# A change to a kernel

A Trainium2 kernel in raw Bass. Each change is traced through the code before it is run; then its result is given, and at the end why.

## The inputs

From the reference program:

~~~python
kernel_name = 'mk_decoder_preln_d1_seqx_r4_7399e6'
~~~

The reference program's inputs, by name, type and shape:

~~~text
x: float32 [4, 512, 1024]
ctx_1024: float32 [4, 1601, 256]
mask_SxS2_ff0: float32 [512, 1601]
L0_attn_wq: float32 [1024, 1024]
L0_attn_wk: float32 [1024, 1024]
L0_attn_wv: float32 [1024, 1024]
L0_attn_wo: float32 [1024, 1024]
L0_ffn_Wq: float32 [64, 1024]
L0_ffn_Wr: float32 [48, 64]
L0_ffn_aux_keys: float32 [256, 64]
L0_ffn_aux_values: float32 [256, 1024]
L0_ffn_Wvd: float32 [64, 1024]
L0_ffn_Wvu: float32 [1024, 64]
L0_ffn_Wu1: float32 [256, 1024]
L0_ffn_bu1: float32 [256]
L0_ffn_Wu2: float32 [1, 256]
L0_ffn_bu2: float32 [1]
L0_ffn_gate_w1: float32 []
L0_ffn_gate_bias: float32 []
L0_ffn_log_rel: float32 [256]
~~~

## The kernel

This version passes the check below. Parts that the changes do not touch are left out, as marked.

~~~python
from contextlib import ExitStack
import concourse.bass as bass
from concourse import mybir
from concourse.alu_op_type import AluOpType as ALU
F32 = mybir.dt.float32
F32R = mybir.dt.float32r
ACT = mybir.ActivationFunctionType
AX = mybir.AxisListType
P = 128
B, S, C = 4, 512, 1024
H, D = 32, 32
G = 8
R = H // G
TOK = B * S
NT = TOK // P
QT = S // P
CC = C // P
KEYS = 1601
KP = 1608
KC = (KP + P - 1) // P
KLAST = KP - (KC - 1) * P
# ... lines 22 to 24 left out
ITS = B * G
# ... lines 26 to 40 left out
def semaphores(nc, keep, stage, names):
    return [keep.enter_context(nc.semaphore(f"{stage}_{n}")) for n in names.split()]
def stage_a(nc, keep, passed, x, wqkvT, rope, ident_d, qk_hi, qk_lo, v_dram):
# ... lines 44 to 75 left out
    with k.ctx:
        ident = k.sb("ident", [P, P])
# ... lines 78 to 97 left out
        T = k.ps("T", [P, 2, 4, P])
# ... lines 99 to 101 left out
        def _(sp):
# ... lines 103 to 131 left out
            sp.dma_start(ident[:, :], ident_d).then_inc(const_in, 16)
# ... lines 133 to 175 left out
        def _(act):
            def split_w(J):
                for p in range(PARTS):
                    act.wait_ge(w_in[p], (J + 1) * 16)
                    wait(act, mm_done, (J - 1) * HT)
                    nc.scalar.activation(WH[:, J % 2, p * PC:(p + 1) * PC, :], wraw[:, p * PC:(p + 1) * PC, :],
                                         ACT.Copy).then_inc(whi_ready, 1)
            def xhi(u):
# ... lines 184 to 186 left out
                nc.scalar.activation(XH[:, :, (u % HT) * P:(u % HT + 1) * P], Tx[:, :, :],
                                     ACT.Copy).then_inc(xhi_ready, 1)
            def shi(r):
                act.wait_ge(rt_ready, r + 1)
                wait(act, st_out[r % 2], r // 2 * 32)
                nc.scalar.activation(st_hi[:, r % 2, :, :], T[:, r % 2, :, :], ACT.Copy).then_inc(shi_ready, 1)
# ... lines 193 to 323 left out
def wait(eng, sem, value):
    if not isinstance(value, int) or value > 0:
        eng.wait_ge(sem, value)
# ... lines 327 to 329 left out
    for it in (0, 1):
# ... lines 331 to 334 left out
    for it in (last - 1, last):
        body(it, it % 2)
def stage_b(nc, keep, passed, ident_d, causal_d, qk_hi, qk_lo, v_dram, ao_hi, ao_lo):
    NB = R * QT
    LAG = 4
    AHEAD = LAG + 1
    RING = 8
# ... lines 342 to 355 left out
    def evac_done(eng, count):
        it, n = count
        wait(eng, ev_act, it * len(ON_ACT) + sum(m < n for m in ON_ACT))
        wait(eng, ev_dve, it * (NB - len(ON_ACT)) + sum(m < n for m in range(NB) if m not in ON_ACT))
    with k.ctx:
        ident = k.sb("ident", [P, P])
# ... lines 362 to 365 left out
        prob = k.sb("prob", [P, RING, S])
        PT = k.sb("PT", [P, 2, R, QT, S])
# ... lines 368 to 376 left out
        T = k.ps("T", [P, 4, S])
        O = k.ps("O", [P, S])
        block = k.ctx.enter_context(nc.Block())
        last_it = ITS - 1
# ... lines 381 to 394 left out
        def _(sp):
            def load(it, s):
                wait(sp, sc_done, (it - 1) * NB)
                for buf, kq, order in ((Q, 0, (qk_hi, qk_hi, qk_lo, qk_lo)), (K, 1, (qk_hi, qk_lo, qk_hi, qk_lo))):
                    for r, src in enumerate(order):
                        sp.dma_start(buf[32 * r:32 * r + 32, s, :, :].bitcast(F32),
                                     src[bass.ds(kq * B * C + it * P, P), :]
                                     .rearrange("(j p) t -> p j t", p=D)).then_inc(in_q[s], 16)
# ... lines 403 to 405 left out
            def store(it, s):
                for ready, buf, dst in ((aoh_ready, aoh, ao_hi), (aol_ready, aol, ao_lo)):
                    sp.wait_ge(ready, it + 1)
                    sp.dma_start(dst[bass.ds(it * P, P), :], buf[:, s, :].bitcast(F32)).then_inc(out_q[s], 16)
# ... lines 410 to 414 left out
            sp.dma_start(ident[:, :], ident_d).then_inc(const_in, 16)
# ... lines 416 to 423 left out
        def _(pool):
            def body(it, s):
# ... lines 426 to 428 left out
                nc.gpsimd.tensor_copy(rexp[:, :, :, :], rinv[:, s, :].rearrange("p (j q) -> p q j", q=QT)
                                      .unsqueeze(3).broadcast_to([P, QT, R, D])).then_inc(rexp_ready, 1)
            pairs(pool, body, last_it)
        @block.tensor
        def _(pe):
            def scores(it, n, s):
                j, qt = n // QT, n % QT
                if n == 0:
                    pe.wait_ge(in_q[s], (turn(it, s) + 1) * 16 * NLOAD)
                i, m = before(it, n, SC_BANK)
                wait(pe, mx_done, i * NB + m + 1)
                cols = max((qt + 1) * P, 256)
                nc.tensor.matmul(SC[:, SC_BANK[n], 0:cols], Q[:, s, j, qt * P:(qt + 1) * P], K[:, s, j, 0:cols],
                                 start=True, stop=True).then_inc(sc_done, 1)
            def transposes(it, n, s):
                pe.wait_ge(ex_done, it * NB + n + 1)
                i, m = before(it, n, T_BANK)
                evac_done(pe, (i, m + 1))
                for c in range(n % QT + 1):
                    last = nc.tensor.transpose(T[:, T_BANK[n], c * P:(c + 1) * P], prob[:, n % RING, c * P:(c + 1) * P],
                                               ident[:, :])
                last.then_inc(tr_done, 1)
            def values(it, c, s):
                if c == 0:
                    pe.wait_ge(v_in[s], (turn(it, s) + 1) * 16)
                    evac_done(pe, (it + 1, 0))
                    wait(pe, ao_ready, it)
                for j in range(R):
                    last = nc.tensor.matmul(O[32 * j:32 * j + 32, c * P:S], V[:, s, c, 32 * j:32 * j + 32],
                                            PT[:, s, j, c, c * P:S], start=c == 0, stop=c == QT - 1)
                if c == QT - 1:
                    last.then_inc(pv_done, 1)
            def spread(it):
                pe.wait_ge(rexp_ready, it + 1)
                pe.wait_ge(osb_ready, it + 1)
                for qt in range(QT):
                    last = nc.tensor.transpose(O[:, qt * P:(qt + 1) * P],
                                               rexp[:, qt, :, :].rearrange("p j d -> p (j d)"), ident[:, :])
                last.then_inc(rb_ready, 1)
            def behind(it, n, s):
                if n in VALUES_AT:
                    values(it - 1, VALUES_AT[n], 1 - s)
                if n == SPREAD_AT:
                    spread(it - 1)
            def body(it, s):
                for n in range(NB):
                    ahead = shifted(it, n, s, AHEAD)
                    if ahead:
                        scores(*ahead)
                    transposes(it, n, s)
                    if not (isinstance(it, int) and it == 0):
                        behind(it, n, s)
            pe.wait_ge(const_in, 32)
            for n in range(AHEAD):
                scores(0, n, 0)
            pairs(pe, body, last_it)
# ... lines 485 to 487 left out
        def _(act):
            def exponent(it, n, s):
                act.wait_ge(mx_done, it * NB + n + 1)
                row = prob[:, n % RING, 0:(n % QT + 1) * P]
                nc.scalar.activation(row, row, ACT.Exp,
                                     bias=nmax[:, s, n:n + 1], scale=-1.0,
                                     accum_out=rsum[:, s, n:n + 1]).then_inc(ex_done, 1)
            def evac(it, n, s):
                j, qt = n // QT, n % QT
                if n == ON_ACT[0]:
                    wait(act, pv_done, it - 1)
                act.wait_ge(tr_done, it * NB + n + 1)
                nc.scalar.activation(PT[:, s, j, 0:qt + 1, qt * P:(qt + 1) * P],
                                     T[:, T_BANK[n], 0:(qt + 1) * P].rearrange("p (c t) -> p c t", t=P),
                                     ACT.Copy).then_inc(ev_act, 1)
            def copy_out(it):
                act.wait_ge(pv_done, it + 1)
                wait(act, ao_ready, it)
                nc.scalar.activation(osb[:, :], O[:, :], ACT.Copy).then_inc(osb_ready, 1)
            def split(it, s):
                act.wait_ge(ao_ready, it + 1)
                wait(act, out_q[s], turn(it, s) * 32)
                nc.scalar.activation(aoh[:, s, :], ao[:, :], ACT.Copy).then_inc(aoh_ready, 1)
            def behind(it, n, s):
                old = shifted(it, n, s, -LAG)
                if old and old[1] in ON_ACT and inside(old[0]):
                    evac(*old)
                if n == OUT_AT and inside(it - 1):
                    copy_out(it - 1)
                if n == SPLIT_AT and inside(it - 2):
                    split(it - 2, s)
            def body(it, s):
                for n in range(NB):
                    exponent(it, n, s)
                    behind(it, n, s)
            pairs(act, body, last_it)
# ... lines 524 to 527 left out
        def _(dve):
            def maxima(it, n, s):
                qt = n % QT
                cols = (qt + 1) * P
                dve.wait_ge(sc_done, it * NB + n + 1)
                wait(dve, tr_done, it * NB + n - RING + 1)
                apart(dve, passed["dve"])
                nc.vector.tensor_tensor_reduce(out=prob[:, n % RING, 0:cols], in0=SC[:, SC_BANK[n], 0:cols],
                                               in1=causal[:, S - cols:S], scale=1.0, scalar=3e38, op0=ALU.add,
                                               op1=ALU.min, accum_out=nmax[:, s, n:n + 1]).then_inc(mx_done, 1)
            def evac(it, n, s):
                j, qt = n // QT, n % QT
                if n == 0:
                    wait(dve, pv_done, it - 1)
                dve.wait_ge(tr_done, it * NB + n + 1)
                nc.vector.tensor_copy(PT[:, s, j, 0:qt + 1, qt * P:(qt + 1) * P],
                                      T[:, T_BANK[n], 0:(qt + 1) * P].rearrange("p (c t) -> p c t", t=P)).then_inc(ev_dve, 1)
# ... lines 545 to 552 left out
            def split(it, s):
                dve.wait_ge(aoh_ready, it + 1)
                nc.vector.tensor_tensor(out=aol[:, s, :], in0=ao[:, :], in1=aoh[:, s, :].bitcast(F32),
                                        op=ALU.subtract).then_inc(aol_ready, 1)
            def behind(it, n, s):
                old = shifted(it, n, s, -LAG)
                if old and old[1] not in ON_ACT and inside(old[0]):
                    evac(*old)
# ... lines 561 to 564 left out
                if n == SPLIT_AT and inside(it - 2):
                    split(it - 2, s)
            def body(it, s):
                for n in range(NB):
                    maxima(it, n, s)
                    behind(it, n, s)
            dve.wait_ge(const_in, 32)
            pairs(dve, body, last_it)
# ... lines 573 to 575 left out
def stage_c(nc, keep, passed, x, woT, ident_d, ao_hi, ao_lo, x1, q2_hi, q2_lo):
# ... lines 577 to 583 left out
    QSCALE = -1.0 / D ** 0.5
    with k.ctx:
        ident = k.sb("ident", [P, P])
# ... lines 587 to 602 left out
        T = k.ps("T", [P, 2, CC, P])
        block = k.ctx.enter_context(nc.Block())
        @block.sync
        def _(sp):
            def load(b, qt):
# ... lines 608 to 611 left out
                for src, dst in ((ao_hi, AH), (ao_lo, AL)):
                    sp.dma_start(dst[:, s, :, :].bitcast(F32),
                                 src[bass.ds(b * C, C), qt * P:(qt + 1) * P]
                                 .rearrange("(c p) t -> p c t", p=P)).then_inc(in_q[s], 16)
                sp.dma_start(xb[:, s, :], x[bass.ds(b * S + qt * P, P), :]).then_inc(in_q[s], 16)
            def store(b, qt):
# ... lines 618 to 620 left out
                sp.dma_start(x1[bass.ds(b * G * S, G * S), :].rearrange("(g q p) c -> q p g c", q=QT, p=P)[qt],
                             res[:, s, :].rearrange("p (g c) -> p g c", g=G)).then_inc(x1_out[s], 16)
                for ready, buf, dst in ((hi_ready, QH, q2_hi), (lo_ready, QL, q2_lo)):
                    sp.wait_ge(ready, n + 1)
                    sp.dma_start(dst[bass.ds(b * C, C), qt * P:(qt + 1) * P].rearrange("(c p) t -> p c t", p=P),
                                 buf[:, s, :, :].bitcast(F32)).then_inc(q_out[s], 16)
            for half in range(2):
                sp.dma_start(wraw[:, half, :, :], woT[:, half * 512:(half + 1) * 512]
                             .rearrange("(c p) n -> p c n", p=P)).then_inc(w_in, 16)
            sp.dma_start(ident[:, :], ident_d).then_inc(const_in, 16)
# ... lines 631 to 653 left out
        def _(act):
            for half in range(2):
                act.wait_ge(w_in, 32)
                nc.scalar.activation(WH[:, half, :, :], wraw[:, half, :, :], ACT.Copy).then_inc(whi_ready, 1)
            with act.Fori(0, B) as b:
                for qt in range(QT):
                    act.wait_ge(xt_ready, b * QT + qt + 1)
                    act.wait_ge(q_out[qt % 2], (b * 2 + qt // 2) * 32)
                    nc.scalar.activation(QH[:, qt % 2, :, :], T[:, qt % 2, :, :], ACT.Copy,
                                         scale=QSCALE).then_inc(hi_ready, 1)
        @block.vector
        def _(dve):
            for half in range(2):
                dve.wait_ge(whi_ready, half + 1)
                nc.vector.tensor_tensor(out=WL[:, half, :, :], in0=wraw[:, half, :, :],
                                        in1=WH[:, half, :, :].bitcast(F32), op=ALU.subtract).then_inc(wlo_ready, 1)
            chain = Chain(dve, chain_s)
            def low(b, qt):
                dve.wait_ge(hi_ready, b * QT + qt + 1)
                nc.vector.scalar_tensor_tensor(out=QL[:, qt % 2, :, :], in0=T[:, qt % 2, :, :], scalar=QSCALE,
                                               in1=QH[:, qt % 2, :, :].bitcast(F32), op0=ALU.mult,
                                               op1=ALU.subtract).then_inc(lo_ready, 1)
            with dve.Fori(0, B) as b:
                chain.base, chain.n = b * 2 * QT, 0
                for qt in range(QT):
# ... lines 679 to 682 left out
                    for half in range(2):
                        cols = slice(half * 512, half * 512 + 512)
                        dve.wait_ge(mm_done, 2 * n + half + 1)
                        nc.vector.tensor_tensor(out=res[:, s, cols], in0=M[:, 2 * s + half, :], in1=xb[:, s, cols],
# ... lines 687 to 700 left out
        def _(pe):
            pe.wait_ge(const_in, 16)
            def rows_t(b, qt):
                pe.wait_ge(xn_ready, b * QT + qt + 1)
                wait(pe, lo_ready, b * QT + qt - 1)
                for c in range(CC):
                    last = nc.tensor.transpose(T[:, qt % 2, c, :], xn[:, c * P:(c + 1) * P], ident[:, :])
                last.then_inc(xt_ready, 1)
            def project(b, qt):
# ... lines 710 to 712 left out
                for half in range(2):
                    for c in range(CC):
                        for q, (a, w) in enumerate(((AH, WH), (AL, WH), (AH, WL))):
                            last = nc.tensor.matmul(M[:, 2 * s + half, :], a[:, s, c, :], w[:, half, c, :],
                                                    start=c == 0 and q == 0, stop=c == CC - 1 and q == 2)
                    last.then_inc(mm_done, 1)
            pe.wait_ge(whi_ready, 2)
            pe.wait_ge(wlo_ready, 2)
            for qt in range(QT):
                project(0, qt)
                if qt:
                    rows_t(0, qt - 1)
            with pe.Fori(1, B) as b:
                for qt in range(QT):
                    project(b, qt)
                    rows_t(b, qt - 1) if qt else rows_t(b - 1, QT - 1)
            rows_t(B - 1, QT - 1)
def stage_d(nc, keep, passed, ident_d, mask_d, ctxT, ctxV, low_rows, q2_hi, q2_lo, x1, x2):
    NB = R * QT
    AHEAD = 3
# ... lines 733 to 745 stand in the diff
    k = Kit(nc, "d")
    (const_in, in0, in1, kraw_in, kraw_hi, k_ready, neg_ready, sc_done, mx_done, ex_done, tr_done, ev_act, ev_dve,
     pv_done, osb_ready, red_ready, rinv_ready, part_ready, sum_ready, out0, out1) = semaphores(
        nc, keep, "d", "const_in in0 in1 kraw_in kraw_hi k_ready neg_ready sc_done mx_done ex_done tr_done ev_act "
        "ev_dve pv_done osb_ready red_ready rinv_ready part_ready sum_ready out0 out1")
    in_q, out_q = [in0, in1], [out0, out1]
    ev = {"act": ev_act, "dve": ev_dve}
    def count(use, it):
        if use == FLUSH:
            return "dve", ITS * TOTAL["dve"] + 1
        i = ORDER.index(use)
        e = USES[i][1]
        return e, it * TOTAL[e] + sum(x == e for _, x in USES[:i + 1])
    def filled(use, it):
        return it * len(USES) + (1 if use == FLUSH else ORDER.index(use) + 1)
    def slot_of(use):
        return 0 if use == FLUSH else ORDER.index(use) % 3
# ... lines 763 to 767 left out
    with k.ctx:
        ident = k.sb("ident", [P, P])
        mask = k.sb("mask", [P, QT, KP])
        lows = k.sb("lows", [P, 1])
        Q = k.sb("Q", [P, 2, R, S], F32R)
        kraw = k.sb("kraw", [P, KP])
        K = k.sb("K", [P, 2, KP], F32R)
        V = k.sb("V", [P, 2, KC, D])
        x1b = k.sb("x1", [P, 2, QT, P])
        res = k.sb("res", [P, 2, QT, P])
        prob = k.sb("prob", [P, RING, KP])
        PT = k.sb("PT", [P, 2, KC, R * P])
        nmax = k.sb("nmax", [P, 2, 2, NB])
        rsum = k.sb("rsum", [P, 2, NB])
        rinv = k.sb("rinv", [P, 2, R])
        osb = k.sb("osb", [P, R * P])
        red = k.sb("red", [P, R, D])
        part = k.sb("part", [P, 2, R, D])
        SC = k.ps("SC", [P, 2, 2, 512])
        T = k.ps("T", [P, 3, 512])
        O = k.ps("O", [P, R * P])
        block = k.ctx.enter_context(nc.Block())
        last_it = ITS - 1
        def turn(it, s):
            return it // 2 if isinstance(it, int) else (it - s) // 2
# ... lines 793 to 798 stand in the diff
                wait(sp, sum_ready, (it - 1) * QT)
                for r, src in enumerate((q2_hi, q2_hi, q2_lo, q2_lo)):
                    sp.dma_start(Q[32 * r:32 * r + 32, s, :, :].bitcast(F32),
                                 src[bass.ds(it * P, P), :].rearrange("(j p) t -> p j t", p=D)).then_inc(in_q[s], 16)
# ... lines 803 to 811 stand in the diff
                             res[:, s, :, :]).then_inc(out_q[s], 16)
            def body(it, s):
                if not (isinstance(it, int) and it == last_it):
                    load(it + 1, 1 - s)
                if not (isinstance(it, int) and it == 0):
                    store(it - 1, 1 - s)
            sp.dma_start(mask[:, :, :], mask_d).then_inc(const_in, 16)
            sp.dma_start(ident[:, :], ident_d).then_inc(const_in, 16)
            sp.dma_start(lows[:, :], low_rows).then_inc(const_in, 16)
            load(0, 0)
            pairs(sp, body, last_it)
            store(last_it, last_it % 2)
            for s in range(2):
                sp.wait_ge(out_q[s], ITS // 2 * 16)
        @block.gpsimd
        def _(pool):
# ... lines 828 to 837 left out
            pairs(pool, body, last_it)
        @block.tensor
        def _(pe):
            def scores(it, n, s, half):
                if n == 0 and half == 0:
                    pe.wait_ge(in_q[s], (turn(it, s) + 1) * 16 * NLOAD)
                    pe.wait_ge(k_ready, it + 1)
                qt, j = n // R, n % R
                wait(pe, mx_done, (it * NB + n) * 2 + half - 1)
                for c in range(2):
                    part_ = half * 2 + c
                    last = nc.tensor.matmul(SC[:, half, c, 0:KQ], Q[:, s, j, qt * P:(qt + 1) * P],
                                            K[:, s, part_ * KQ:(part_ + 1) * KQ], start=True, stop=True)
                last.then_inc(sc_done, 1)
            def bank(use, it):
                u, i = before(use, it)
                e, c = count(u, i)
                wait(pe, ev[e], c)
                return slot_of(use)
            def transposes(it, n, g):
                qt, j = n // R, n % R
                if g == 0:
                    pe.wait_ge(ex_done, it * NB + n + 1)
                b = bank(("full", qt, j, g), it)
                for c in range(4):
                    last = nc.tensor.transpose(T[:, b, c * P:(c + 1) * P],
                                               prob[:, n % RING, (4 * g + c) * P:(4 * g + c + 1) * P], ident[:, :])
                last.then_inc(tr_done, 1)
            def last_chunk(it, qt):
                b = bank(("last", qt), it)
                for j in range(R):
                    last = nc.tensor.transpose(T[0:KLAST, b, j * P:(j + 1) * P],
                                               prob[:, (qt * R + j) % RING, (KC - 1) * P:KP], ident[:, :])
                last.then_inc(tr_done, 1)
            def values(it, qt, s, r):
                if r == 0:
                    for use in (("full", qt, R - 1, 2), ("last", qt)):
                        e, c = count(use, it)
                        wait(pe, ev[e], c)
                    wait(pe, osb_ready, it * QT + qt)
                for c in range(4):
                    tile = slice(32 * c, 32 * c + 32)
                    if r < 3:
                        nc.tensor.matmul(O[tile, :], V[:, s, 4 * r + c, :], PT[:, qt % 2, 4 * r + c, :],
                                         start=r == 0, stop=False)
                    else:
                        cols = slice(c * P, (c + 1) * P)
                        last = nc.tensor.matmul(O[tile, cols], V[0:KLAST, s, KC - 1, :],
                                                PT[0:KLAST, qt % 2, KC - 1, cols], start=False, stop=True)
                if r == 3:
                    last.then_inc(pv_done, 1)
            def way_out(it, qt, at, at_it):
                b = bank(at, at_it)
                pe.wait_ge(osb_ready, it * QT + qt + 1)
                for j in range(R):
                    last = nc.tensor.transpose(T[:, b, j * P:(j + 1) * P], osb[:, j * P:(j + 1) * P], ident[:, :])
                last.then_inc(tr_done, 1)
            def body(it, s):
# ... lines 896 to 925 stand in the diff
                    scores(0, n, 0, half)
            pairs(pe, body, last_it)
            for r in range(4):
                values(last_it, QT - 1, last_it % 2, r)
            way_out(last_it, QT - 1, FLUSH, ITS)
        @block.scalar
        def _(act):
            def exponent(it, n, s):
                act.wait_ge(mx_done, (it * NB + n + 1) * 2)
                nc.scalar.activation(prob[:, n % RING, :], prob[:, n % RING, :], ACT.Exp,
                                     bias=nmax[:, s, 1, n:n + 1], scale=-1.0,
                                     accum_out=rsum[:, s, n:n + 1]).then_inc(ex_done, 1)
            def evac(it, n, g):
                qt, j = n // R, n % R
                use = ("full", qt, j, g)
                if j == 0 and g == 0:
                    wait(act, pv_done, it * QT + qt - 1)
                act.wait_ge(tr_done, filled(use, it))
# ... lines 944 to 949 stand in the diff
                nc.scalar.activation(osb[:, :], O[:, :], ACT.Copy).then_inc(osb_ready, 1)
            def split_keys(it, s):
                act.wait_ge(kraw_in, (it + 1) * 64)
                wait(act, sc_done, (it - 1) * NB * 2)
                nc.scalar.activation(K[:, s, :], kraw[:, :], ACT.Copy).then_inc(kraw_hi, 1)
            def body(it, s):
# ... lines 956 to 969 stand in the diff
            split_keys(0, 0)
            exponent(0, 0, 0)
            pairs(act, body, last_it)
            copy_out(last_it, QT - 1)
        @block.vector
        def _(dve):
            def maxima(it, n, s, half):
                qt = n // R
                m = (it * NB + n) * 2 + half
                dve.wait_ge(sc_done, m + 1)
                if half == 0:
                    unit, j = n // R, n % R
                    u = ("last", unit - 2) if unit >= 2 else ("last", unit + 2)
                    i = it if unit >= 2 else it - 1
                    wait(dve, tr_done, filled(u, i))
                    start = 3e38
                else:
                    dve.wait_ge(mx_done, m)
                    start = nmax[:, s, 0, n:n + 1]
                cols = slice(half * 2 * KQ, (half + 1) * 2 * KQ)
                apart(dve, passed["dve"])
                nc.vector.tensor_tensor_reduce(
                    out=prob[:, n % RING, cols].rearrange("p (c k) -> p c k", k=KQ), in0=SC[:, half, :, 0:KQ],
                    in1=mask[:, qt, cols].rearrange("p (c k) -> p c k", k=KQ), scale=1.0, scalar=start,
                    op0=ALU.add, op1=ALU.min, accum_out=nmax[:, s, half, n:n + 1]).then_inc(mx_done, 1)
            def evac(it, use):
                dve.wait_ge(tr_done, filled(use, it))
                b = slot_of(use)
                if use[0] == "full":
                    _, qt, j, g = use
                    if j == 0:
                        wait(dve, pv_done, it * QT + qt - 1)
                    out = PT[:, qt % 2, 4 * g:4 * g + 4, j * P:(j + 1) * P]
                    src = T[:, b, :].rearrange("p (c t) -> p c t", t=P)
                else:
                    out, src = PT[0:KLAST, use[1] % 2, KC - 1, :], T[0:KLAST, b, :]
                nc.vector.tensor_copy(out, src).then_inc(ev_dve, 1)
            def finish(it, qt, s, use, at_it):
                dve.wait_ge(tr_done, filled(use, at_it))
                n = it * QT + qt
                wait(dve, part_ready, n)
                nc.vector.tensor_reduce(out=red[:, :, :], in_=T[:, slot_of(use), :]
                                        .rearrange("p (j k d) -> p j d k", j=R, k=4), axis=AX.X,
                                        op=ALU.add).then_inc(ev_dve, 1)
                nc.vector.reciprocal(rinv[:, qt % 2, :], rsum[:, s, qt * R:(qt + 1) * R]).then_inc(rinv_ready, 1)
                dve.wait_ge(ev_dve, count(use, at_it)[1])
                dve.wait_ge(rinv_ready, n + 1)
                wait(dve, sum_ready, n - 1)
                nc.vector.tensor_tensor(out=part[:, qt % 2, :, :], in0=red[:, :, :],
                                        in1=rinv[:, qt % 2, :].unsqueeze(2).broadcast_to([P, R, D]),
                                        op=ALU.mult).then_inc(part_ready, 1)
            def split_keys(it, s):
                dve.wait_ge(kraw_hi, it + 1)
                nc.vector.scalar_tensor_tensor(out=K[:, s, :], in0=K[:, s, :].bitcast(F32), scalar=lows[:, :],
                                               in1=kraw[:, :], op0=ALU.mult, op1=ALU.add).then_inc(k_ready, 1)
            def body(it, s):
                last = isinstance(it, int) and it == last_it
# ... lines 1027 to 1048 stand in the diff
            dve.wait_ge(const_in, 48)
            nc.vector.tensor_scalar(out=mask[:, :, :], in0=mask[:, :, :], scalar1=-1.0, scalar2=None,
                                    op0=ALU.mult).then_inc(neg_ready, 1)
            dve.wait_ge(neg_ready, 1)
            split_keys(0, 0)
            for n in range(AHEAD):
                for half in range(2):
                    maxima(0, n, 0, half)
            pairs(dve, body, last_it)
            finish(last_it, QT - 1, last_it % 2, FLUSH, ITS)
def stage_e(nc, keep, passed, ident_d, w1_d, wrT_d, keysT_d, avT_d, wvdT_d, wvuT_d, vecs_d, scal_d, x2, out):
    N1 = BOT + HU
    outer = Kit(nc, "e")
    (const_in, in0, in1, in2, in3, chain_s, var_ready, rstd_ready, hn_ready, xt_ready, ht_ready, um_ready, sum_ready,
# ... lines 1063 to 1071 left out
    with outer.ctx:
        ident = outer.sb("ident", [P, P])
# ... lines 1074 to 1081 left out
        QT_ = outer.sb("QT", [BOT, TOK])
# ... lines 1083 to 1086 left out
        with k.ctx:
# ... lines 1088 to 1103 left out
            T = k.ps("T", [P, 2, CC, P])
# ... lines 1105 to 1109 left out
            def _(sp):
                for dst, src in ((ident, ident_d), (w1, w1_d), (wrT, wrT_d), (keysT, keysT_d), (avT, avT_d),
# ... lines 1112 to 1115 left out
                with sp.Fori(0, B) as b:
                    for qt in range(QT):
                        sp.wait_ge(in_q[qt], b * 16)
                        sp.dma_start(X2[:, bass.ds(b * QT + qt, 1), :].rearrange("p o (g c) -> p (o g) c", g=G),
                                     x2[bass.ds(b * G * S, G * S), :]
# ... lines 1121 to 1128 left out
            def _(pool):
                pool.memset(expo[:, :], -0.5).then_inc(expo_ready, 1)
                pool.wait_ge(expo_ready, 1)
                def body(t, m, b):
# ... lines 1133 to 1136 left out
                    x_t = X2[:, bass.ds(t, 1), :].rearrange("p o c -> p (o c)")
# ... lines 1138 to 1140 left out
            def _(pe):
# ... lines 1142 to 1148 left out
                def rows_t(t, m):
                    pe.wait_ge(hn_ready, t + 1)
                    wait(pe, ht_ready, t - 1)
                    for c in range(CC):
                        last = nc.tensor.transpose(T[:, m % 2, c, :], hn[:, m % 2, c * P:(c + 1) * P], ident[:, :])
# ... lines 1154 to 1162 left out
                def query_t(t, m):
                    pe.wait_ge(q_ready, t + 1)
                    wait(pe, qt_ready, t)
                    if isinstance(t, int) and t == 0:
                        pe.wait_ge(rk_ready, 1)
                    apart(pe, passed["pe"])
                    nc.tensor.transpose(QP[0:BOT, 0:P], qsb[:, m % 2, :], ident[:, :]).then_inc(qt_done, 1)
                def body(t, m, b):
                    rows_t(t, m)
                    if not (isinstance(t, int) and t < 2):
                        query_t(t - 2, m)
                    if not (isinstance(t, int) and t < 1):
# ... lines 1175 to 1180 left out
            def _(act):
                act.wait_ge(rk_done, 1)
                nc.scalar.activation(rkT[:, :], QP[0:RD, 0:NS], ACT.Copy).then_inc(rk_ready, 1)
                act.wait_ge(av_done, 1)
                nc.scalar.activation(AV[:, :, :].rearrange("p a b -> p (a b)"), AP_[:, 0:2 * BOT],
                                     ACT.Copy).then_inc(av_ready, 1)
                def copy_t(t, m):
                    act.wait_ge(xt_ready, t + 1)
                    wait(act, um_ready, t - 1)
                    nc.scalar.activation(hT[:, m % 2, :, :], T[:, m % 2, :, :], ACT.Copy).then_inc(ht_ready, 1)
                def query(t, m):
                    act.wait_ge(um_ready, t + 1)
                    wait(act, qt_done, t - 1)
                    nc.scalar.activation(qsb[:, m % 2, :], U[:, m % 2, 0:BOT], ACT.Copy).then_inc(q_ready, 1)
# ... lines 1195 to 1198 left out
                def query_out(t):
                    act.wait_ge(qt_done, t + 1)
                    nc.scalar.activation(QT_[:, bass.ds(t * P, P)], QP[0:BOT, 0:P], ACT.Copy).then_inc(qt_ready, 1)
                def body(t, m, b):
                    copy_t(t, m)
                    if not (isinstance(t, int) and t < 2):
                        query_out(t - 2)
                    if not (isinstance(t, int) and t < 1):
# ... lines 1207 to 1214 left out
            def _(dve):
                chain = Chain(dve, chain_s)
                dve.wait_ge(const_in, NCONST * 16)
                def front(t, m, b):
                    x_t = X2[:, bass.ds(t, 1), :].rearrange("p o c -> p (o c)")
                    dve.wait_ge(in_q[m], (b + 1) * 16)
                    nc.vector.bn_stats(stats[:, 0, :], X2[:, bass.ds(t, 1), 0:512].rearrange("p o c -> p (o c)"))
                    chain(nc.vector.bn_stats(stats[:, 1, :],
                                             X2[:, bass.ds(t, 1), 512:1024].rearrange("p o c -> p (o c)")))
# ... lines 1224 to 1228 left out
                    chain(nc.vector.tensor_scalar(out=varh[:, bass.ds(t, 1)], in0=mv[:, 1:2], scalar1=rstd[:, :],
# ... lines 1230 to 1242 left out
                def learned(t):
# ... lines 1244 to 1249 left out
                    nc.vector.tensor_copy(learn[:, bass.ds(t, 1)], lrn[:, :]).then_inc(learn_ready, 1)
                def body(t, m, b):
                    back = not (isinstance(t, int) and t < 1)
# ... lines 1253 to 1262 left out
        stage_e2(nc, keep, passed, ident, X2, keysT, wrT, rkT, AV, wvuT, log_rel, scal, QT_, varh, learn, out)
def stage_e2(nc, keep, passed, ident, X2, keysT, wrT, rkT, AV, wvuT, log_rel, scal, QT_, varh, learn, out):
# ... lines 1265 to 1274 left out
    with k.ctx:
# ... lines 1276 to 1308 left out
        def _(sp):
            def body(t, s):
                sp.wait_ge(o_ready, 2 * t + 2)
                sp.dma_start(out[bass.ds(t * P, P), :], ob[:, s, :]).then_inc(out_q[s], 16)
# ... lines 1313 to 1316 left out
        def _(pe):
# ... lines 1318 to 1329 left out
            def retrieve(t, s):
                pe.wait_ge(w_ready, t + 1)
                wait(pe, wt_ready, t)
                for m in range(2):
                    last = nc.tensor.transpose(WT[:, m * P:(m + 1) * P], w[:, s, m * P:(m + 1) * P], ident[:, :])
# ... lines 1335 to 1352 left out
        def _(act):
# ... lines 1354 to 1358 left out
            def query(t, s):
                wait(act, ra_done, t - 1)
                nc.scalar.activation(q_s[:, s, :], QT_[:, bass.ds(t * P, P)], ACT.Copy).then_inc(q_ready, 1)
            def routed(t):
                act.wait_ge(rq_done, t + 1)
                wait(act, ra_done, t)
                nc.scalar.activation(rq[:, :], RQ[0:RD, 0:P], ACT.Copy).then_inc(rq_ready, 1)
# ... lines 1366 to 1371 left out
            def retrieved(t):
                act.wait_ge(wt_done, t + 1)
                wait(act, tv_done, t)
                nc.scalar.activation(wt[:, :, :].rearrange("p a b -> p (a b)"), WT[:, 0:2 * P],
                                     ACT.Copy).then_inc(wt_ready, 1)
                act.wait_ge(tv_done, t + 1)
                wait(act, o_done, 2 * t)
                nc.scalar.activation(tv[:, :], TV[0:BOT, 0:P], ACT.Copy).then_inc(tv_ready, 1)
# ... lines 1380 to 1388 left out
        def _(dve):
# ... lines 1390 to 1441 left out
            def finish(t, s):
                chain2.base, chain2.n = t * FIN, 0
                dve.wait_ge(w_ready, t + 1)
                chain2(nc.vector.reciprocal(rws[:, :], wsum[:, s:s + 1]))
                chain2(nc.vector.tensor_tensor(out=fac[:, :], in0=rws[:, :], in1=gate[:, bass.ds(t, 1)], op=ALU.mult))
                wait(dve, out_q[s], (t // 2 if isinstance(t, int) else (t - s) // 2) * 16)
                for m in range(2):
                    dve.wait_ge(o_done, 2 * t + m + 1)
                    nc.vector.scalar_tensor_tensor(
                        out=ob[:, s, m * 512:(m + 1) * 512], in0=OUT[:, m, :], scalar=fac[:, :],
                        in1=X2[:, bass.ds(t, 1), m * 512:(m + 1) * 512].rearrange("p o c -> p (o c)"),
                        op0=ALU.mult, op1=ALU.add).then_inc(o_ready, 1)
                dve.wait_ge(o_ready, 2 * t + 2)
# ... lines 1455 to 1532 left out
~~~

## The check

Each version is built for the chip and then run in the instruction-level simulator with its race detector on. The run must end, and the outputs must be finite and agree with the reference within bounds. A version can fail by a data race, a semaphore race, a deadlock, NaN or inf, wrong values, a read of memory that it has not written, or a refusal by the build. The simulator fills memory that was never written with NaN and refuses most reads of bytes that still belong to an earlier tile. The race detector takes semaphore waits and drains, with what follows from them, as order. Queue order serves between TensorE's matmuls and transposes, except in the row-tile case below; on another engine it does not order a compute instruction's write after an earlier compute instruction's read, whatever the distance. It also counts as data races, when nothing orders them, two engines on one PSUM bank and 32-partition quadrant, reads included; two matmuls from different row tiles of one tiling mode into one bank and quadrant; and two Pool instructions in which different Q7 cores both read or both write the same 16 partitions, the cores being counted from each operand's start partition. A wait on an engine's compute instruction covers its earlier compute instructions. Most reads of SBUF or PSUM bytes last written under another tensor's name are refused, padding included.

## Change 1, to the kernel above

~~~diff
--- before.py
+++ after.py
@@ -733,13 +733,19 @@
     NLOAD = 6
     RING = 8
     FULL = (KC - 1) // 4
+    PE_PLAN = ["s0 g0 pv s1 g1 g2"] * 3 + ["s0 g0 out s1 g1 last g2"]
+    DVE_PLAN = ["m0 m1 g1"] * 3 + ["m0 out m1 g1 last"]
+    ACT_PLAN = ["e g0 g2"] * 3 + ["e g0 g2 copy"]
     USES = []
     for _qt in range(QT):
         for _j in range(R):
-            for _g in range(FULL):
-                USES.append((("full", _qt, _j, _g), "dve" if _g == 1 else "act"))
-        USES.append((("last", _qt), "dve"))
-        USES.append((("out", _qt), "dve"))
+            for _w in PE_PLAN[_j].split():
+                if _w[0] == "g":
+                    USES.append((("full", _qt, _j, int(_w[1])), "act" if _w in ACT_PLAN[_j].split() else "dve"))
+                if _w == "last":
+                    USES.append((("last", _qt), "act" if _w in ACT_PLAN[_j].split() else "dve"))
+                if _w == "out":
+                    USES.append((("out", _qt), "dve"))
     ORDER = [u for u, _ in USES]
     TOTAL = {e: sum(x == e for _, x in USES) for e in ("act", "dve")}
     FLUSH = ("flush",)
@@ -793,6 +799,9 @@
         @block.sync
         def _(sp):
             def load(it, s):
+                wait(sp, k_ready, it)
+                for r in range(4):
+                    sp.dma_start(kraw[32 * r:32 * r + 32, :], ctxT[bass.ds(it * D, D), :]).then_inc(kraw_in, 16)
                 wait(sp, sc_done, (it - 1) * NB * 2)
                 apart(sp, passed["sp"])
                 wait(sp, pv_done, (it - 1) * QT)
@@ -803,9 +812,6 @@
                 sp.dma_start(V[:, s, :, :], ctxV[bass.ds(it * P, P), :, :]).then_inc(in_q[s], 16)
                 sp.dma_start(x1b[:, s, :, :], x1[bass.ds(it * S, S), :]
                              .rearrange("(q p) c -> p q c", p=P)).then_inc(in_q[s], 16)
-                wait(sp, k_ready, it)
-                for r in range(4):
-                    sp.dma_start(kraw[32 * r:32 * r + 32, :], ctxT[bass.ds(it * D, D), :]).then_inc(kraw_in, 16)
             def store(it, s):
                 sp.wait_ge(sum_ready, (it + 1) * QT)
                 sp.dma_start(x2[bass.ds(it * S, S), :].rearrange("(q p) c -> p q c", p=P),
@@ -896,30 +902,31 @@
                 for n in range(NB):
                     qt, j = n // R, n % R
                     ahead = n + AHEAD
-                    for half in range(2):
-                        if ahead < NB:
-                            scores(it, ahead, s, half)
-                        elif not (isinstance(it, int) and it == last_it):
-                            scores(it + 1, ahead - NB, 1 - s, half)
-                        if half == 0:
-                            transposes(it, n, 0)
-                            transposes(it, n, 1)
-                    transposes(it, n, 2)
                     prev = (it, qt - 1, s) if qt else (it - 1, QT - 1, 1 - s)
                     none = isinstance(it, int) and it == 0 and qt == 0
-                    if not none and j < 3:
-                        values(*prev, j)
-                        if j == 2:
-                            values(*prev, 3)
-                    if j == R - 1:
-                        last_chunk(it, qt)
-                        if none:
-                            b = bank(("out", 0), 0)
-                            for m in range(R):
-                                last = nc.tensor.transpose(T[:, b, m * P:(m + 1) * P], prob[:, m, 0:P], ident[:, :])
-                            last.then_inc(tr_done, 1)
-                        else:
-                            way_out(prev[0], prev[1], ("out", qt), it)
+                    for w in PE_PLAN[j].split():
+                        if w[0] == "s":
+                            half = int(w[1])
+                            if ahead < NB:
+                                scores(it, ahead, s, half)
+                            elif not (isinstance(it, int) and it == last_it):
+                                scores(it + 1, ahead - NB, 1 - s, half)
+                        if w[0] == "g":
+                            transposes(it, n, int(w[1]))
+                        if w == "pv" and not none:
+                            values(*prev, j)
+                            if j == 2:
+                                values(*prev, 3)
+                        if w == "last":
+                            last_chunk(it, qt)
+                        if w == "out":
+                            if none:
+                                b = bank(("out", 0), 0)
+                                for m in range(R):
+                                    last = nc.tensor.transpose(T[:, b, m * P:(m + 1) * P], prob[:, m, 0:P], ident[:, :])
+                                last.then_inc(tr_done, 1)
+                            else:
+                                way_out(prev[0], prev[1], ("out", qt), it)
             pe.wait_ge(const_in, 48)
             for n in range(AHEAD):
                 for half in range(2):
@@ -944,6 +951,10 @@
                 nc.scalar.activation(PT[:, qt % 2, 4 * g:4 * g + 4, j * P:(j + 1) * P],
                                      T[:, slot_of(use), :].rearrange("p (c t) -> p c t", t=P),
                                      ACT.Copy).then_inc(ev_act, 1)
+            def evac_last(it, qt):
+                act.wait_ge(tr_done, filled(("last", qt), it))
+                nc.scalar.activation(PT[0:KLAST, qt % 2, KC - 1, :], T[0:KLAST, slot_of(("last", qt)), :],
+                                     ACT.Copy).then_inc(ev_act, 1)
             def copy_out(it, qt):
                 act.wait_ge(pv_done, it * QT + qt + 1)
                 wait(act, tr_done, filled(("out", qt), it))
@@ -956,14 +967,18 @@
                 last = isinstance(it, int) and it == last_it
                 for n in range(NB):
                     qt, j = n // R, n % R
-                    if n + 1 < NB:
-                        exponent(it, n + 1, s)
-                    elif not last:
-                        exponent(it + 1, 0, 1 - s)
-                    evac(it, n, 0)
-                    evac(it, n, 2)
-                    if j == 3 and not (isinstance(it, int) and it == 0 and qt == 0):
-                        copy_out(*((it, qt - 1) if qt else (it - 1, QT - 1)))
+                    for w in ACT_PLAN[j].split():
+                        if w == "e":
+                            if n + 1 < NB:
+                                exponent(it, n + 1, s)
+                            elif not last:
+                                exponent(it + 1, 0, 1 - s)
+                        if w[0] == "g":
+                            evac(it, n, int(w[1]))
+                        if w == "last":
+                            evac_last(it, qt)
+                        if w == "copy" and not (isinstance(it, int) and it == 0 and qt == 0):
+                            copy_out(*((it, qt - 1) if qt else (it - 1, QT - 1)))
                     if n == 5 and not last:
                         split_keys(it + 1, 1 - s)
             act.wait_ge(const_in, 48)
@@ -1027,22 +1042,25 @@
                 for n in range(NB):
                     qt, j = n // R, n % R
                     ahead = n + AHEAD
-                    for half in range(2):
-                        if ahead < NB:
-                            maxima(it, ahead, s, half)
-                        elif not last:
-                            maxima(it + 1, ahead - NB, 1 - s, half)
-                        if half == 0:
-                            evac(it, ("full", qt, j, 1))
-                    if j == R - 1:
-                        evac(it, ("last", qt))
-                        if isinstance(it, int) and it == 0 and qt == 0:
-                            dve.wait_ge(tr_done, filled(("out", 0), 0))
-                            nc.vector.tensor_copy(osb0[:, :], T[:, slot_of(("out", 0)), 0:1]).then_inc(ev_dve, 1)
-                        elif qt:
-                            finish(it, qt - 1, s, ("out", qt), it)
-                        else:
-                            finish(it - 1, QT - 1, 1 - s, ("out", 0), it)
+                    for w in DVE_PLAN[j].split():
+                        if w[0] == "m":
+                            half = int(w[1])
+                            if ahead < NB:
+                                maxima(it, ahead, s, half)
+                            elif not last:
+                                maxima(it + 1, ahead - NB, 1 - s, half)
+                        if w[0] == "g":
+                            evac(it, ("full", qt, j, int(w[1])))
+                        if w == "last":
+                            evac(it, ("last", qt))
+                        if w == "out":
+                            if isinstance(it, int) and it == 0 and qt == 0:
+                                dve.wait_ge(tr_done, filled(("out", 0), 0))
+                                nc.vector.tensor_copy(osb0[:, :], T[:, slot_of(("out", 0)), 0:1]).then_inc(ev_dve, 1)
+                            elif qt:
+                                finish(it, qt - 1, s, ("out", qt), it)
+                            else:
+                                finish(it - 1, QT - 1, 1 - s, ("out", 0), it)
                     if n == 6 and not last:
                         split_keys(it + 1, 1 - s)
             osb0 = red[:, 0, 0:1]
~~~

### Trace

1. The hunks, in order.
 - Hunk 1: adds `PE_PLAN`, `DVE_PLAN`, `ACT_PLAN` and builds `USES` from `PE_PLAN` and `ACT_PLAN`. This touches `slot_of`, `filled`, `count` and so the three banks of `T`, plus `tr_done`, `ev_act`, `ev_dve`.
 - Hunks 2 and 3: in SP's `load`, the four `kraw` DMAs with their `k_ready` wait move to the front.
 - Hunk 4: PE's body follows `PE_PLAN`. `values` moves between g0 and s1; g1 moves behind s1; for j = 3 `out` follows g0 and `last` precedes g2.
 - Hunk 5: adds `evac_last` on ACT (`T` to `PT`).
 - Hunk 6: ACT's body follows `ACT_PLAN`: e, g0, g2, and at j = 3 copy.
 - Hunk 7: DVE's body follows `DVE_PLAN`: m0 m1 g1, and at j = 3 m0 out m1 g1 last.

2. Indices of `USES`. Each qt has 3 + 3 + 3 + 5 = 14 uses, 56 per iteration, the same total as before.
 - qt 0: j = 0 is 0 to 2, j = 1 is 3 to 5, j = 2 is 6 to 8. For j = 3: g0 9, out 10, g1 11, last 12, g2 13.
 - qt 1: j = 0 is 14 to 16, j = 1 is 17 to 19, j = 2 is 20 to 22. For j = 3: g0 23, out 24, g1 25, last 26, g2 27.
 - Every g0 and g2 belongs to act; g1, last and out belong to dve.
 Does PE issue in this order? Its loop walks the same strings, so its tr_done increments agree with `filled`. ACT evacuates g0, g2 and DVE evacuates out, g1, last; both are subsequences of `USES`, so `count` agrees as well. `evac_last` is never called, since no ACT plan holds "last".

3. SP. `load(0, 0)` has `wait(sp, k_ready, 0)`, which vanishes. `load(1, 1)` waits k_ready 1, met by DVE's `split_keys(0, 0)` before its loop. `load(2, 0)` waits k_ready 2, from DVE's `split_keys` at n = 6 of iteration 0. That split needs ACT's split at n = 5, which needs kraw_in 128, already issued by `load(1, 1)`. The old `kraw` bytes are protected by the same k_ready wait, since DVE's split reads `kraw` last and ACT's precedes it through kraw_hi. No cycle comes from this move.

4. Iteration 0, qt 0. At n = 3 PE does s0 (scores 6), g0 at index 9, then the `none` form of out at index 10.
 - That form reads `prob[:, m, 0:P]` for m 0 to 3. Are they exponentiated? `transposes(0, 3, 0)` in front waits `ex_done` 4, so yes.
 - Index 10 is slot 1. The preceding use of that slot is 7, j = 2's g1, which DVE evacuates in its j = 2 trip.
 - DVE at n = 3: m0, then the wait for tr_done `filled(("out", 0), 0)` = 11, met. Then m1, needing PE's s1, which follows out.
 - g1 at 11 takes slot 2 after use 8 (ACT). last at 12 takes slot 0 after use 9 (ACT's g0). g2 at 13 takes slot 1 after use 10 (DVE's out).
 ACT's g2 waits tr_done 14, which PE reaches. `copy` is skipped for qt 0. The first unit runs through.

5. Could the move of g2 behind last expose `prob`? `maxima` for n = 8 to 11 waits only `filled(("last", 0), 0)` = 13, while slot 3 is still read by g2, whose increment is the 14th. However, maxima(11) also waits on `sc_done` for scores 11, issued by PE at n = 8, long after g2 of n = 3. A wait on an engine's compute instruction covers its earlier compute instructions, so that read is ordered.

6. Iteration 0, qt 1, n = 4 to 6. At n = 4 PE does s0, g0, then `values(0, 0, 0, 0)`. It waits for the evacuations of `("full", 0, 3, 2)` by ACT and `("last", 0)` by DVE, both finished in the n = 3 trips without help from later PE work. The wait `osb_ready` has value 0 and vanishes. At n = 5 r = 1 runs; at n = 6 r = 2 and r = 3, and `pv_done` becomes 1. After n = 6, tr_done is 23.

7. n = 7, j = 3, on PE: `s0 g0 out s1 g1 last g2`. s0 issues scores 10. g0 has index 23, waits `ex_done` 8 (ACT's `exponent` 7 in its n = 6 trip), and raises tr_done to 24. Next is `way_out(0, 0, ("out", 1), 0)`. Its line `pe.wait_ge(osb_ready, it * QT + qt + 1)` asks for osb_ready >= 1. Who raises it? Only `copy_out`, through `nc.scalar.activation(osb[:, :], O[:, :], ACT.Copy).then_inc(osb_ready, 1)`.

8. n = 7 on ACT: `e g0 g2 copy`. `exponent(0, 8, 0)` waits mx_done 18. DVE's maxima(8) ran at n = 5, when tr_done could reach 13, so this passes. `evac(0, 7, 0)` waits tr_done 24: met. `evac(0, 7, 2)` executes `act.wait_ge(tr_done, filled(use, it))` with use index 27, so it asks for 28. Only after that does the plan reach copy, where `copy_out(0, 0)` would raise osb_ready to 1.

9. Can tr_done reach 28 without osb_ready? The missing increments are out (25), g1 (26), last (27) and g2 (28). All sit behind the osb_ready wait in PE's own stream, beginning with out itself. PE waits for ACT's copy, and ACT waits for PE's g2. Is osb_ready already 1 from elsewhere? The copy at n = 3 is excluded by `not (isinstance(it, int) and it == 0 and qt == 0)`, and the closing `copy_out(last_it, QT - 1)` comes after all bodies. It is still 0. The Trainium skill's architecture overview describes each engine as having its own instruction stream, with semaphores as the link. Its PSUM page calls ScalarE's queue strict FIFO, so copy cannot overtake the blocked evacuation.

10. Does the former order explain the constant? There g2 and last preceded out on PE, so ACT could drain g2, copy, and release out. Here out is in front of g2 while ACT still has copy behind g2, and the cycle is new. DVE does not break it: after m0 it enters `finish`, which waits tr_done `filled(("out", 1), 0)` = 25, and it never writes osb_ready.

11. Remaining places. `values` at j = 0 precedes g1 and g2 of its own unit, but needs only evacuations of the prior unit. The DVE `finish` order out, m1 follows PE's out, s1. No race is met before n = 7, and the stop is independent of timing.

12. Weighing. The plans' indices, slots, `prob` protection and `kraw` move all hold. The cycle at n = 7 of iteration 0 in stage d is certain on every schedule: PE holds for osb_ready >= 1 at tr_done 24, and ACT holds for tr_done >= 28 before the copy that would raise osb_ready. The forecast is a deadlock.

Verdict before the run: it deadlocks (chance of passing: 2 in 100).

### Result

The version deadlocked.

~~~text
DeadlockException: Deadlock detected!
simulate(): machine quiescent with 47 timeline(s) still parked — deadlock:
  core 0 I-12292: parked on SemWait { wait: SyncWait { sync_type: semaphore, id: 183, ant_name: Some("d_tr_done"), wait_mode: sem_ge_imm, wait_value: Some(28), wait_reg: None }, receive_overhead_ns: 8 }
  core 0 I-13364: parked on SemWait { wait: SyncWait { sync_type: semaphore, id: 183, ant_name: Some("d_tr_done"), wait_mode: sem_ge_imm, wait_value: Some(25), wait_reg: None }, receive_overhead_ns: 7 }
  core 0 I-8643: parked on SemWait { wait: SyncWait { sync_type: semaphore, id: 180, ant_name: Some("d_sc_done"), wait_mode: sem_ge_imm, wait_value: Some(32), wait_reg: None }, receive_overhead_ns: 0 }
  core 0 I-8798: parked on SemWait { wait: SyncWait { sync_type: semaphore, id: 190, ant_name: Some("d_part_ready"), wait_mode: sem_ge_imm, wait_value: Some(1), wait_reg: None }, receive_overhead_ns: 35 }
[cut]
~~~

## Trying a fix

Steps 7 to 9 found this fault. The message shows ACT's `evac(0, 7, 2)` parked on d_tr_done 28 and DVE's `finish` on d_tr_done 25, while `way_out` lacks osb_ready 1. Copy must precede g2 in `ACT_PLAN`, which keeps the early `out`. The list is cut.

~~~diff
--- before.py
+++ after.py
@@ -736,5 +736,5 @@
     PE_PLAN = ["s0 g0 pv s1 g1 g2"] * 3 + ["s0 g0 out s1 g1 last g2"]
     DVE_PLAN = ["m0 m1 g1"] * 3 + ["m0 out m1 g1 last"]
-    ACT_PLAN = ["e g0 g2"] * 3 + ["e g0 g2 copy"]
+    ACT_PLAN = ["e g0 g2"] * 3 + ["e g0 copy g2"]
     USES = []
     for _qt in range(QT):
~~~

At n = 7 copy needs pv_done 1, raised at n = 6, and tr_done 11, so osb_ready reaches 1 before ACT waits for 28. PE then issues out, s1, g1, last and g2; DVE's `finish` frees the slot g2 takes. `USES`, counts and slots stay the same, because copy is no use of `T`. The remaining risk is a fault in later iterations or at the left-out `before`, hidden until now; passing is likely. Chance of passing: 90 in 100.

The patched version passed the check.

The run confirms that "e g0 copy g2" breaks the cycle in the simulator; the patched version was not run on a chip. The patch cures the fault and keeps the early `out`. It gives up ACT's g2 evacuation ahead of the copy: use 27 now leaves its slot only after `copy_out`. Returning `out` behind g2 in `PE_PLAN` would also break this cycle, but undo that part of the change. `out` would then have to move behind `last` in `DVE_PLAN` too, or PE's `out` would wait for DVE's evacuation of g1 while DVE waits for `out` in front of it.

## Why change 1 failed

The waits of the engines' queues must not form a ring, in which each engine waits for an increment that stands behind the next engine's wait. The old plan was safe because PE issued g2 and last before `way_out`, so ACT's copy could stand behind g2.

A chip would hang as well. The waits are real semaphore waits in independent instruction streams, and the Trainium skill's page on debugging hangs lists unsatisfiable semaphore waits as a cause.

The trace in hindsight. The forecast of a deadlock was right, and steps 7 to 9 decided it. Step 11 is too narrow where it says that `values` needs only evacuations of the prior unit: from n = 8 on, r = 0 also waits `osb_ready` at `it * QT + qt`, though the stop at n = 7 does not depend on it. `d_sc_done` parked at 32 fits SP being past the `k_ready` 2 wait of `load(2, 0)`, which supports step 3's view that the `kraw` move adds no cycle up to there. The patched version keeps that move and passes with it, so it settles the rest of step 3 for the check.

To carry over. When a change reorders several engines' issue plans over shared counting semaphores, place each producer and consumer in its own queue and look for a ring of two or more engines in which the increment that each engine waits for sits behind the next engine's wait. Include the first trip where guarded work such as `copy_out` becomes active.
